# First raw-engine version of the five-layer graph network with residual layer norms: edge sums, node updates, and the semaphore protocol across all five engines

A Trainium2 kernel in raw Bass, reviewed for correctness before it was run.

## The reference

~~~python
import numpy as np
import jax
import jax.numpy as jnp
def _softmax(x, axis=-1):
    return jax.nn.softmax(x, axis=axis)
def _gelu(x):
    return jax.nn.gelu(x, approximate=True)
def _silu(x):
    return jax.nn.silu(x)
def _sigmoid(x):
    return jax.nn.sigmoid(x)
def _layernorm(x, axis=-1, eps=1e-05):
    m = jnp.mean(x, axis=axis, keepdims=True)
    v = jnp.var(x, axis=axis, keepdims=True)
    return (x - m) / jnp.sqrt(v + eps)
def _scatter_add(tgt, idx, src, axis=0):
    return tgt.at[idx].add(src)
def _segment_sum(src, seg, n):
    return jax.ops.segment_sum(src, seg, n)
kernel_name = 'mk_gnn_resnorm_d2_gnn_r8_c187a4'
def setup_inputs(seed: int=0):
    np.random.seed(seed)
    _w = jnp.asarray
    def _rec_inputs():
        import jax
        import jax.numpy as jnp
        _gk = jax.random.key(seed)
        x = -0.000202 + 1 * jax.random.normal(jax.random.fold_in(_gk, 1), (12500, 64), jnp.float32)
        src = jax.random.randint(jax.random.fold_in(_gk, 2), (200000,), 0, 12500, jnp.int32)
        dst = jax.random.randint(jax.random.fold_in(_gk, 3), (200000,), 0, 12500, jnp.int32)
        _o = jnp.argsort(dst, stable=True)
        src = src[_o]
        dst = dst[_o]
        edge_attr_16 = -5.3897e-05 + 0.999841 * jax.random.normal(jax.random.fold_in(_gk, 11), (200000, 16), jnp.float32)
        return (x, src, dst, edge_attr_16)
    x, src, dst, edge_attr_16 = _rec_inputs()
    def _L0_gnn_setup():
        import jax, jax.numpy as jnp
        import numpy as np
        N, E, D, ED, H, O = (12500, 200000, 64, 16, 64, 64)
        key = jax.random.key(seed)
        ks = jax.random.split(key, 8)
        fan_in = 2 * D + ED
        s = 1.0 / np.sqrt(fan_in)
        return {'x': jax.random.normal(ks[0], (N, D), dtype=jnp.float32), 'edge_attr': jax.random.normal(ks[1], (E, ED), dtype=jnp.float32), 'edge_index': jax.random.randint(ks[2], (2, E), 0, N, dtype=jnp.int32), 'W1': jax.random.normal(ks[3], (fan_in, H), dtype=jnp.float32) * s, 'b1': jnp.zeros((H,), dtype=jnp.float32), 'W2': jax.random.normal(ks[4], (2 * H + ED, H), dtype=jnp.float32) * s, 'b2': jnp.zeros((H,), dtype=jnp.float32), 'W3': jax.random.normal(ks[5], (2 * H + ED, O), dtype=jnp.float32) * s, 'b3': jnp.zeros((O,), dtype=jnp.float32)}
    _L0_gnn_all = _L0_gnn_setup()
    _L0_gnn_in = {k: v for k, v in _L0_gnn_all.items() if k in ('W1', 'b1', 'W2', 'b2', 'W3', 'b3')}
    del _L0_gnn_all
    def _L1_gnn_setup():
        import jax, jax.numpy as jnp
        import numpy as np
        N_NODES = 12500
        N_EDGES = 200000
        D = 64
        def _gcn_conv(x, W, b, src, dst, norm, n_nodes):
            h = x @ W
            msgs = h[src] * norm[:, None]
            out = jax.ops.segment_sum(msgs, dst, num_segments=n_nodes)
            return out + b
        key = jax.random.key(seed)
        ks = jax.random.split(key, 6)
        x = jax.random.normal(ks[0], (N_NODES, D), dtype=jnp.float32)
        edge_index = jax.random.randint(ks[1], (2, N_EDGES), 0, N_NODES, dtype=jnp.int64)
        W1 = jax.random.normal(ks[2], (D, D), dtype=jnp.float32) / np.sqrt(D)
        b1 = jax.random.normal(ks[3], (D,), dtype=jnp.float32) * 0.02
        W2 = jax.random.normal(ks[4], (D, D), dtype=jnp.float32) / np.sqrt(D)
        b2 = jax.random.normal(ks[5], (D,), dtype=jnp.float32) * 0.02
        return {'x': x, 'edge_index': edge_index, 'W1': W1, 'b1': b1, 'W2': W2, 'b2': b2}
    _L1_gnn_all = _L1_gnn_setup()
    _L1_gnn_in = {k: v for k, v in _L1_gnn_all.items() if k in ('W1', 'b1', 'W2', 'b2')}
    del _L1_gnn_all
    return {'x': x, 'src': src, 'dst': dst, 'edge_attr_16': edge_attr_16, 'L0_gnn_W1': _L0_gnn_in['W1'], 'L0_gnn_b1': _L0_gnn_in['b1'], 'L0_gnn_W2': _L0_gnn_in['W2'], 'L0_gnn_b2': _L0_gnn_in['b2'], 'L0_gnn_W3': _L0_gnn_in['W3'], 'L0_gnn_b3': _L0_gnn_in['b3'], 'L1_gnn_W1': _L1_gnn_in['W1'], 'L1_gnn_b1': _L1_gnn_in['b1'], 'L1_gnn_W2': _L1_gnn_in['W2'], 'L1_gnn_b2': _L1_gnn_in['b2']}
def reference(x, src, dst, edge_attr_16, L0_gnn_W1, L0_gnn_b1, L0_gnn_W2, L0_gnn_b2, L0_gnn_W3, L0_gnn_b3, L1_gnn_W1, L1_gnn_b1, L1_gnn_W2, L1_gnn_b2):
    import jax
    import jax.numpy as jnp
    def _L0_gnn_ref(x, edge_attr, edge_index, W1, b1, W2, b2, W3, b3):
        import jax, jax.numpy as jnp
        import numpy as np
        N, E, D, ED, H, O = (12500, 200000, 64, 16, 64, 64)
        src = edge_index[0]
        dst = edge_index[1]
        n_nodes = x.shape[0]
        def conv(h, W, b):
            m = jnp.concatenate([h[dst], h[src], edge_attr], axis=1) @ W + b
            return jax.ops.segment_sum(m, dst, num_segments=n_nodes)
        h = jax.nn.relu(conv(x, W1, b1))
        h = jax.nn.relu(conv(h, W2, b2))
        return conv(h, W3, b3)
    def _L1_gnn_ref(x, edge_index, W1, b1, W2, b2):
        import jax, jax.numpy as jnp
        import numpy as np
        N_NODES = 12500
        N_EDGES = 200000
        D = 64
        def _gcn_conv(x, W, b, src, dst, norm, n_nodes):
            h = x @ W
            msgs = h[src] * norm[:, None]
            out = jax.ops.segment_sum(msgs, dst, num_segments=n_nodes)
            return out + b
        n = x.shape[0]
        loop = jnp.arange(n, dtype=edge_index.dtype)
        src = jnp.concatenate([edge_index[0], loop])
        dst = jnp.concatenate([edge_index[1], loop])
        deg = jax.ops.segment_sum(jnp.ones_like(src, dtype=x.dtype), dst, num_segments=n)
        dinv = jax.lax.rsqrt(deg)
        norm = dinv[src] * dinv[dst]
        h = _gcn_conv(x, W1, b1, src, dst, norm, n)
        h = jax.nn.relu(h)
        out = _gcn_conv(h, W2, b2, src, dst, norm, n)
        return out
    edge_index = jnp.stack([src, dst])
    x = _layernorm(x + _L0_gnn_ref(x, edge_attr_16, edge_index, L0_gnn_W1, L0_gnn_b1, L0_gnn_W2, L0_gnn_b2, L0_gnn_W3, L0_gnn_b3), axis=-1)
    x = _layernorm(x + _L1_gnn_ref(x, edge_index, L1_gnn_W1, L1_gnn_b1, L1_gnn_W2, L1_gnn_b2), axis=-1)
    return x
_drawn_inputs = setup_inputs
def setup_inputs(seed=0):
    import zlib
    import numpy as np
    out = dict(_drawn_inputs(seed))
    spreads = {'L0_gnn_b1': (0.0, 0.1), 'L0_gnn_b2': (0.0, 0.575), 'L0_gnn_b3': (0.0, 2.0)}
    factors = {'L1_gnn_b1': 4.618, 'L1_gnn_b2': 3.348}
    for name, (base, spread) in spreads.items():
        noise = np.random.default_rng([zlib.crc32(name.encode()), seed]).standard_normal(out[name].shape)
        drawn = base * np.exp(spread * noise) if base else spread * noise
        out[name] = jnp.asarray(drawn.astype(out[name].dtype))
    for name, factor in factors.items():
        out[name] = (out[name] * factor).astype(out[name].dtype)
    return out
~~~

## The kernel

A first version; none has passed the check yet.

The kernel runs three edge-attributed graph convolutions and two GCN layers, with both residual layer norms, in one program. Sorted edges are taken in groups of 1024: source rows are gathered by index, a one-hot of the destination offset turns the segment sum into eight accumulating matmuls, and the 128-node window is added into a resident sum, with a fallback for groups that span more than one window. Node updates run on transposed batches of 448 nodes. A second copy of the features in partitions 64–127 supplies each node's own term, and the results go to DRAM tables that the next layer gathers from. All ordering is by hand-written semaphores, double-buffered by parity.

~~~python
from contextlib import ExitStack
import concourse.bass as bass
from concourse import mybir
F32 = mybir.dt.float32
I32 = mybir.dt.int32
ALU = mybir.AluOpType
ACT = mybir.ActivationFunctionType
AX = mybir.AxisListType
LAYERS = 5
LN1, GCN1, LN2 = 2, 3, 4
def bass_gnn_resnorm(nc, x, src, dst, edge_attr, W, b, out):
    N, D = x.shape
    E, ED = edge_attr.shape
    P = 128
    TILES = 8
    GROUP = TILES * P
    GROUPS = -(-E // GROUP)
    GROUPS += GROUPS % 2
    WINDOW = 128
    WINDOWS = -(-N // WINDOW)
    FULL = E // GROUP
    TAIL = (E - FULL * GROUP) // TILES
    assert FULL == GROUPS - 1 and TAIL * TILES + FULL * GROUP == E
    TURN = 112
    TURNS = 4
    BATCH = TURN * TURNS
    BATCHES = -(-N // BATCH)
    assert BATCHES % 2 == 0 and BATCH <= 512
    NODES = max(BATCHES * BATCH, N - 1 + WINDOW, WINDOWS * WINDOW)
    EXTRA = ED + 1
    HELD = D + EXTRA
    SLOT = 96
    EPS = 1e-5
    with ExitStack() as ctx:
        def sb(name, shape, dt=F32):
            return ctx.enter_context(nc.sbuf_tensor(name, shape, dt))
        def pb(name):
            return ctx.enter_context(nc.psum_tensor(name, [P, 512], F32))
        def sem(name):
            return ctx.enter_context(nc.semaphore(name))
        table_a = nc.dram_tensor("table_a", (BATCHES * BATCH, D), F32).ap()
        table_b = nc.dram_tensor("table_b", (BATCHES * BATCH, D), F32).ap()
        least_dram = nc.dram_tensor("least_dram", (1, GROUPS), F32).ap()
        wide_dram = nc.dram_tensor("wide_dram", (1, GROUPS), F32).ap()
        tables = [x, table_a, table_b, table_a, table_b]
        sums_own = sb("sums_own", [P, NODES])
        edge_deg = sb("edge_deg", [P, NODES])
        resid = sb("resid", [P, BATCHES * BATCH])
        src_all = sb("src_all", [P, GROUPS * TILES], I32)
        near = sb("near", [P, GROUPS, TILES])
        least_all = sb("least_all", [P, GROUPS])
        least_row = sb("least_row", [1, GROUPS], I32)
        wide_row = sb("wide_row", [1, GROUPS], I32)
        index = [sb(f"index{k}", [P, TILES], I32) for k in range(2)]
        gathered = sb("gathered", [P, 2, TILES, SLOT])
        edge_in = sb("edge_in", [P, 2, TILES * ED])
        onehot = sb("onehot", [P, 2, TILES, WINDOW])
        far = sb("far", [P, 2, TILES])
        far_onehot = sb("far_onehot", [P, TILES, WINDOW])
        count = sb("count", [P, WINDOW])
        count_far = sb("count_far", [P, WINDOW])
        count_i = sb("count_i", [P, P], I32)
        ident = sb("ident", [P, P])
        center = sb("center", [D, 2 * D])
        mean = sb("mean", [D, 2 * D])
        deg_row = sb("deg_row", [EXTRA, 2 * D])
        weights = sb("weights", [P, LAYERS, 2 * D])
        edge_w = sb("edge_w", [EXTRA, 3, 2 * D])
        bias = sb("bias", [P, 2])
        zeros = sb("zeros", [D, 1])
        shift = sb("shift", [P, 2])
        turned = sb("turned", [TURN, 2, TURNS, D])
        stages = sb("stages", [P, 3, 2, BATCH])
        r_stage, q_stage, d_stage = (stages[:, n, :, :] for n in range(3))
        h_stage = sb("h_stage", [D, 2, BATCH])
        by_group = resid[0:GROUPS // 2, 0:2 * GROUP].bitcast(I32)
        by_group_f = resid[0:GROUPS // 2, 2 * GROUP:4 * GROUP]
        bounds = resid[0:GROUPS // 2, 4 * GROUP:4 * GROUP + 6]
        dst_i = edge_deg[:, 0:GROUPS * TILES].bitcast(I32)
        dst_f = edge_deg[:, GROUPS * TILES:2 * GROUPS * TILES]
        x_in = stages[0:TURN, :, :, :].rearrange("p n k c -> p (n k c)")[:, 0:2 * TURNS * 2 * D]
        x_in = x_in.rearrange("p (k q h d) -> p k q h d", k=2, q=TURNS, h=2)
        row_f = h_stage[0:1, 0, 0:2 * GROUPS].rearrange("o (k g) -> o k g", k=2)
        window = [pb(f"window{k}") for k in range(2)]
        side = [pb(f"side{k}") for k in range(2)]
        conv = [pb(f"conv{k}") for k in range(2)]
        turn = [pb(f"turn{k}") for k in range(2)]
        names = ("src_in dst_in group_in weights_in const const_i cleared prep least_out least_in "
                 "near_ready index_ready edge_ready onehot_ready summed added group_done "
                 "far_onehot far_summed far_added x_turned resid_ready deg_ready conv_ready "
                 "own_ready cleared_sums result_ready centered squared variance dinv_ready "
                 "new_resid scaled turned_ready rows_ready row_done halves rstd_ready edge_added sums_done own_first far_prep deg_root var_root passages").split()
        S = {n: sem(n) for n in names}
        landed = [[sem(f"landed{k}_{j}") for j in range(TILES)] for k in range(2)]
        edge_landed = [sem(f"edge_landed{k}") for k in range(2)]
        x_landed = [sem(f"x_landed{k}") for k in range(2)]
        stored = [sem(f"stored{k}") for k in range(2)]
        def before(layer, layers=range(LAYERS)):
            return BATCHES * sum(1 for other in layers if other < layer)
        def reach(eng, s, value):
            if not (isinstance(value, int) and value <= 0):
                eng.wait_ge(s, value)
        def reach_alone(eng, s, value):
            if not (isinstance(value, int) and value <= 0):
                eng.wait_ge(s, value)
                if not isinstance(value, int):
                    eng.sem_inc(S["passages"], 1)
        def rounds(eng, body, start, stop):
            with eng.Fori(start, stop) as it:
                body(it)
        X_ROUNDS = BATCHES // 2
        SUM_ROUNDS = GROUPS // 2
        assert X_ROUNDS < SUM_ROUNDS
        block = ctx.enter_context(nc.Block())
        def cols(batch):
            return bass.ds(batch * BATCH, BATCH)
        @block.sync
        def _(sp):
            sp.wait_ge(S["cleared"], 3)
            full, tail = FULL * GROUP, TAIL
            for host, held, s in ((src, src_all, "src_in"), (dst, dst_i, "dst_in")):
                sp.dma_start(held[:, 0:FULL * TILES].rearrange("p (g j) -> p g j", j=TILES),
                             host[0:full].rearrange("(g p j) -> p g j", p=P, j=TILES)).then_inc(S[s], 16)
                sp.dma_start(held[0:tail, FULL * TILES:GROUPS * TILES],
                             host[full:E].rearrange("(p j) -> p j", j=TILES)).then_inc(S[s], 16)
            pairs = GROUPS // 2
            sp.dma_start(by_group[0:pairs - 1, :],
                         dst[0:(pairs - 1) * 2 * GROUP].rearrange("(p e) -> p e", p=pairs - 1)).then_inc(S["group_in"], 16)
            sp.dma_start(by_group[pairs - 1:pairs, 0:E - (pairs - 1) * 2 * GROUP],
                         dst[(pairs - 1) * 2 * GROUP:E].rearrange("(p e) -> p e", p=1)).then_inc(S["group_in"], 16)
            sp.wait_ge(S["prep"], 7)
            sp.dma_start(least_dram.rearrange("o (p k) -> (o p) k", k=2), bounds[:, 0:2]).then_inc(S["least_out"], 16)
            sp.dma_start(wide_dram.rearrange("o (p k) -> (o p) k", k=2), bounds[:, 4:6]).then_inc(S["least_out"], 16)
            sp.wait_ge(S["least_out"], 32)
            sp.dma_start(least_all[:, :], least_dram.to_broadcast((P, GROUPS))).then_inc(S["least_in"], 16)
            sp.dma_start(row_f[:, 0, :], least_dram).then_inc(S["least_in"], 16)
            sp.dma_start(row_f[:, 1, :], wide_dram).then_inc(S["least_in"], 16)
            n = 0
            for layer in range(LAYERS):
                for half in range(2):
                    c = slice(half * D, (half + 1) * D)
                    if layer < GCN1:
                        parts = ((weights[0:D, layer, c], W[layer][D:2 * D, :]),
                                 (weights[D:2 * D, layer, c], W[layer][0:D, :]),
                                 (edge_w[0:ED, layer, c], W[layer][2 * D:2 * D + ED, :]),
                                 (edge_w[ED:EXTRA, layer, c], b[layer].rearrange("(o d) -> o d", o=1)))
                    else:
                        parts = ((weights[0:D, layer, c], W[layer]), (weights[D:2 * D, layer, c], W[layer]),
                                 (bias[half * D:half * D + D, layer - GCN1:layer - GCN1 + 1],
                                  b[layer].rearrange("(d o) -> d o", o=1)))
                    for to, of in parts:
                        sp.dma_start(to, of).then_inc(S["weights_in"], 16)
                        n += 1
            assert n == WEIGHT_LOADS
            def attributes(g, k, rows):
                reach(sp, S["edge_ready"], g - 1)
                first = g * GROUP
                sp.dma_start(edge_in[0:rows, k, :],
                             edge_attr[bass.ds(first, rows * TILES), :].rearrange("(p j) d -> p (j d)", j=TILES)
                             ).then_inc(edge_landed[k], 16)
            def nodes_of(batch, k, count):
                reach(sp, S["x_turned"], batch - 1)
                whole, rest = divmod(count, TURN)
                for half in range(2):
                    of = x[bass.ds(batch * BATCH, whole * TURN), :].rearrange("(q p) d -> p q d", p=TURN)
                    sp.dma_start(x_in[:, k, 0:whole, half, :], of).then_inc(x_landed[k], 16)
                    if rest:
                        sp.dma_start(x_in[0:rest, k, whole, half, :], x[N - rest:N, :]).then_inc(x_landed[k], 16)
            def x_round(it):
                for k in range(2):
                    batch = it * 2 + k
                    nodes_of(batch, k, min(BATCH, N - batch * BATCH) if isinstance(it, int) else BATCH)
                    attributes(batch, k, P)
            def edge_round(it):
                for k in range(2):
                    g = it * 2 + k
                    attributes(g, k, TAIL if isinstance(it, int) and g == FULL else P)
            x_round(0)
            rounds(sp, x_round, 1, X_ROUNDS - 1)
            x_round(X_ROUNDS - 1)
            rounds(sp, edge_round, X_ROUNDS, SUM_ROUNDS - 1)
            edge_round(SUM_ROUNDS - 1)
            for layer in range(LAYERS):
                def store(it):
                    for k in range(2):
                        batch = it * 2 + k
                        reach(sp, S["rows_ready"], before(layer) + batch + 1)
                        if layer < LAYERS - 1:
                            to = tables[layer + 1][cols(batch), :].rearrange("(q p) d -> p q d", p=TURN)
                            sp.dma_start(to, turned[:, k, :, :]).then_inc(stored[k], 16)
                        elif not isinstance(it, int) or (batch + 1) * BATCH <= N:
                            to = out[cols(batch), :].rearrange("(q p) d -> p q d", p=TURN)
                            sp.dma_start(to, turned[:, k, :, :]).then_inc(stored[k], 16)
                        else:
                            whole = (N - batch * BATCH) // TURN
                            first = batch * BATCH
                            rest = N - first - whole * TURN
                            sp.dma_start(out[first:first + whole * TURN, :].rearrange("(q p) d -> p q d", p=TURN),
                                         turned[:, k, 0:whole, :]).then_inc(stored[k], 16)
                            sp.dma_start(out[N - rest:N, :], turned[0:rest, k, whole, :]).then_inc(stored[k], 16)
                rounds(sp, store, 0, BATCHES // 2 - 1)
                store(BATCHES // 2 - 1)
            sp.wait_ge(stored[0], 16 * LAYERS * BATCHES // 2)
            sp.wait_ge(stored[1], 16 * (LAYERS * BATCHES // 2 + 1))
        @block.gpsimd
        def _(pool):
            pool.memset(src_all[:, :], 0).then_inc(S["cleared"], 1)
            pool.iota(count_i[:, :], pattern=[[1, P]], base=0, channel_multiplier=0).then_inc(S["const_i"], 1)
            pool.wait_ge(S["const"], 1)
            pool.iota(count_i[:, :], pattern=[[1, P]], base=0, channel_multiplier=-1).then_inc(S["const_i"], 1)
            pool.wait_ge(S["const"], 2)
            pool.iota(count_i[0:D, :], pattern=[[0, 2], [1, D]], base=0, channel_multiplier=-1).then_inc(S["const_i"], 1)
            pool.wait_ge(S["const"], 3)
            pool.iota(count_i[0:EXTRA, :], pattern=[[0, P]], base=0, channel_multiplier=1).then_inc(S["const_i"], 1)
            for layer in range(LAYERS):
                first = layer * GROUPS
                if layer:
                    for k in range(2):
                        pool.wait_ge(stored[k], 16 * layer * BATCHES // 2)
                    pool.wait_ge(S["cleared_sums"], layer * BATCHES)
                    pool.wait_ge(S["own_ready"], layer * BATCHES)
                def gather(it):
                    for k in range(2):
                        reach_alone(pool, S["index_ready"], first + it * 2 + k + 1)
                        for j in range(TILES):
                            pool.indirect_dma_start(
                                out=gathered[:, k, j, 0:D], out_offset=None, in_=tables[layer],
                                in_offset=bass.IndirectOffsetOnAxis(ap=index[k][:, j:j + 1], axis=0),
                            ).then_inc(landed[k][j], 16)
                rounds(pool, gather, 0, SUM_ROUNDS)
                if layer < LAYERS - 1:
                    def clear(it):
                        for k in range(2):
                            batch = it * 2 + k
                            reach_alone(pool, S["conv_ready"], before(layer) + batch + 1)
                            pool.tensor_copy(sums_own[0:D, cols(batch)], zeros[:, :].to_broadcast((D, BATCH))).then_inc(S["cleared_sums"], 1)
                            if layer == LN1:
                                reach(pool, S["halves"], before(layer, (0, LN1, LN2)) + batch + 1)
                                reach_alone(pool, S["new_resid"], batch + 1)
                                pool.tensor_tensor(sums_own[D:2 * D, cols(batch)], resid[D:2 * D, cols(batch)],
                                                   edge_deg[D:2 * D, cols(batch)], ALU.mult).then_inc(S["own_ready"], 1)
                            if layer == GCN1:
                                reach_alone(pool, S["squared"], before(layer, (LN1, GCN1, LN2)) + batch + 1)
                                pool.tensor_tensor(sums_own[D:2 * D, cols(batch)], q_stage[D:2 * D, k, :],
                                                   edge_deg[D:2 * D, cols(batch)], ALU.mult).then_inc(S["own_ready"], 1)
                    rounds(pool, clear, 0, BATCHES // 2)
        @block.scalar
        def _(act):
            act.wait_ge(S["src_in"], 32)
            act.wait_ge(S["const"], 10)
            for layer in range(LAYERS):
                first = layer * GROUPS
                def feed(it):
                    for k in range(2):
                        g = it * 2 + k
                        reach_alone(act, S["group_done"], first + g - 1)
                        act.copy(index[k][:, :], src_all[:, bass.ds(g * TILES, TILES)]).then_inc(S["index_ready"], 1)
                        if layer == 0:
                            reach(act, edge_landed[k], it * 16 + 16)
                            act.copy(gathered[:, k, :, D:D + ED],
                                     edge_in[:, k, :].rearrange("p (j d) -> p j d", d=ED)).then_inc(S["edge_ready"], 1)
                feed(0)
                rounds(act, feed, 1, SUM_ROUNDS)
                def rows(it):
                    for k in range(2):
                        batch = it * 2 + k
                        n = before(layer) + batch
                        if layer < LN1:
                            reach(act, S["conv_ready"], n + 1)
                            reach(act, S["turned_ready"], n - 1)
                            act.activation(h_stage[:, k, :], conv[k][0:D, 0:BATCH], ACT.Relu).then_inc(S["result_ready"], 1)
                        if layer in (LN1, LN2):
                            reach(act, S["centered"], before(layer, (LN1, LN2)) + batch + 1)
                            reach(act, S["rstd_ready"], before(layer, (LN1, LN2)) + batch - 1)
                            act.activation(q_stage[0:D, k, :], window[k][0:D, 0:BATCH], ACT.Square).then_inc(S["squared"], 1)
                        if layer == LN1:
                            reach(act, S["result_ready"], n - 1)
                            reach(act, S["dinv_ready"], batch + 1)
                            act.activation(d_stage[:, k, :], conv[k][:, 0:BATCH], ACT.Sqrt,
                                           bias=shift[:, 0:1]).then_inc(S["deg_root"], 1)
                        if layer == GCN1:
                            reach(act, S["scaled"], before(layer, (LN1, GCN1, LN2)) + batch + 1)
                            reach(act, S["result_ready"], n - 1)
                            reach(act, S["own_ready"], n - 1)
                            act.activation(q_stage[:, k, :], r_stage[:, k, :], ACT.Relu,
                                           bias=bias[:, 0:1]).then_inc(S["squared"], 1)
                    if layer in (LN1, LN2):
                        for k in range(2):
                            reach(act, S["variance"], before(layer, (LN1, LN2)) + it * 2 + k + 1)
                            act.activation(q_stage[:, k, :], side[k][:, 0:BATCH], ACT.Sqrt,
                                           bias=shift[:, 1:2]).then_inc(S["var_root"], 1)
                    for k in range(2):
                        batch = it * 2 + k
                        n = before(layer) + batch
                        reach(act, S["turned_ready"], n + 1)
                        reach(act, stored[k], (layer * BATCHES // 2 + it) * 16)
                        act.copy(turned[:, k, :, :].rearrange("p q d -> p (q d)"),
                                 turn[k][0:TURN, 0:TURNS * D]).then_inc(S["rows_ready"], 1)
                act.wait_ge(S["weights_in"], 16 * WEIGHT_LOADS)
                rows(0)
                rounds(act, rows, 1, BATCHES // 2)
        @block.vector
        def _(dve):
            dve.memset(dst_i[:, :], -1).then_inc(S["cleared"], 1)
            dve.memset(by_group, -1).then_inc(S["cleared"], 1)
            dve.wait_ge(S["const_i"], 1)
            dve.tensor_copy(count[:, :], count_i[:, 0:WINDOW]).then_inc(S["const"], 1)
            dve.wait_ge(S["const_i"], 2)
            dve.tensor_scalar(ident[:, :], count_i[:, :], 0.0, None, ALU.is_equal).then_inc(S["const"], 1)
            dve.wait_ge(S["const_i"], 3)
            dve.tensor_scalar(center[:, :], count_i[0:D, :], 0.0, -1.0 / D, ALU.is_equal, ALU.add).then_inc(S["const"], 1)
            dve.wait_ge(S["const_i"], 4)
            dve.tensor_scalar(deg_row[:, :], count_i[0:EXTRA, :], float(ED), None, ALU.is_equal).then_inc(S["const"], 1)
            dve.memset(mean[:, :], 1.0 / D).then_inc(S["const"], 1)
            dve.memset(zeros[:, :], 0.0).then_inc(S["const"], 1)
            dve.memset(shift[:, 0:1], 1.0).then_inc(S["const"], 1)
            dve.memset(shift[:, 1:2], EPS).then_inc(S["const"], 1)
            dve.memset(gathered[:, :, :, D + ED:HELD], 1.0).then_inc(S["const"], 1)
            dve.memset(sums_own[:, :], 0.0).then_inc(S["const"], 1)
            pair = "p (k e) -> p k e"
            dve.wait_ge(S["group_in"], 32)
            dve.tensor_copy(by_group_f, by_group).then_inc(S["prep"], 1)
            dve.wait_ge(S["prep"], 1)
            dve.tensor_reduce(bounds[:, 2:4], by_group_f.rearrange(pair, k=2), AX.X, ALU.max).then_inc(S["prep"], 1)
            held = by_group.bitcast(F32)
            dve.tensor_scalar(held, by_group_f, 0.0, float(N), ALU.is_lt, ALU.mult).then_inc(S["prep"], 1)
            dve.wait_ge(S["prep"], 3)
            dve.tensor_tensor(held, held, by_group_f, ALU.add).then_inc(S["prep"], 1)
            dve.wait_ge(S["prep"], 4)
            dve.tensor_reduce(bounds[:, 0:2], held.rearrange(pair, k=2), AX.X, ALU.min).then_inc(S["prep"], 1)
            dve.wait_ge(S["prep"], 5)
            dve.tensor_tensor(bounds[:, 2:4], bounds[:, 2:4], bounds[:, 0:2], ALU.subtract).then_inc(S["prep"], 1)
            dve.wait_ge(S["prep"], 6)
            dve.tensor_scalar(bounds[:, 4:6], bounds[:, 2:4], float(WINDOW), None, ALU.is_ge).then_inc(S["prep"], 1)
            dve.wait_ge(S["least_in"], 48)
            dve.tensor_copy(least_row[:, :], row_f[:, 0, :]).then_inc(S["row_done"], 1)
            dve.tensor_copy(wide_row[:, :], row_f[:, 1, :]).then_inc(S["row_done"], 1)
            dve.wait_ge(S["dst_in"], 32)
            dve.tensor_copy(dst_f, dst_i).then_inc(S["near_ready"], 1)
            dve.wait_ge(S["near_ready"], 1)
            dve.tensor_tensor(near[:, :, :], dst_f.rearrange("p (g j) -> p g j", j=TILES),
                              least_all[:, :].unsqueeze(2).to_broadcast((P, GROUPS, TILES)),
                              ALU.subtract).then_inc(S["near_ready"], 1)
            dve.wait_ge(S["near_ready"], 2)
            dve.memset(edge_deg[:, :], 0.0).then_inc(S["near_ready"], 1)
            dve.wait_ge(S["near_ready"], 3)
            def of_group(targets, g):
                return targets[:, bass.ds(g, 1), :].rearrange("p o j -> p (o j)")
            def spread(targets):
                return targets.unsqueeze(2).to_broadcast((P, TILES, WINDOW))
            def each(row):
                return row.unsqueeze(1).to_broadcast((P, TILES, WINDOW))
            def take_x(batch, k):
                reach(dve, S["x_turned"], batch + 1)
                dve.tensor_scalar(resid[:, cols(batch)], conv[k][:, 0:BATCH], 0.0, None,
                                  ALU.add).then_inc(S["resid_ready"], 1)
            for layer in range(LAYERS):
                first = layer * GROUPS
                def build(g, k):
                    reach(dve, S["group_done"], first + g - 1)
                    dve.tensor_tensor(onehot[:, k, :, :], each(count[:, :]), spread(of_group(near, g)),
                                      ALU.is_equal).then_inc(S["onehot_ready"], 1)
                def add_at(bank, at, done, edge_done):
                    where = bass.ds(at, WINDOW)
                    dve.tensor_tensor(sums_own[0:D, where], bank[0:D, 0:WINDOW], sums_own[0:D, where],
                                      ALU.add).then_inc(done, 1)
                    if layer == 0:
                        dve.tensor_tensor(edge_deg[0:EXTRA, where], bank[D:HELD, 0:WINDOW],
                                          edge_deg[0:EXTRA, where], ALU.add).then_inc(edge_done, 1)
                def add(g, k):
                    reach(dve, S["summed"], first + g + 1)
                    reach(dve, S["added"], first + g)
                    if layer == 0:
                        reach(dve, S["edge_added"], g)
                    at = dve.value_load(least_row[0:1, bass.ds(g, 1)], min_val=0, max_val=N - 1)
                    add_at(window[k], at, S["added"], S["edge_added"])
                    wide = dve.value_load(wide_row[0:1, bass.ds(g, 1)], min_val=0, max_val=1)
                    with dve.If(wide > 0):
                        reach(dve, S["added"], first + g + 1)
                        if layer == 0:
                            reach(dve, S["edge_added"], g + 1)
                        dve.tensor_scalar(far[:, 0, :], of_group(near, g), least_all[:, bass.ds(g, 1)], 1.0,
                                          ALU.add, ALU.add).then_inc(S["far_prep"], 1)
                        dve.tensor_scalar(far[:, 1, :], of_group(near, g), float(WINDOW), None,
                                          ALU.is_ge).then_inc(S["far_prep"], 1)
                        dve.tensor_scalar(count_far[:, :], count[:, :], 1.0, None, ALU.add).then_inc(S["far_prep"], 1)
                        dve.wait_ge(S["far_prep"], 3)
                        dve.tensor_tensor(far[:, 0, :], far[:, 0, :], far[:, 1, :], ALU.mult).then_inc(S["far_prep"], 1)
                        dve.wait_ge(S["far_prep"], 4)
                        steps = 3 if layer == 0 else 2
                        dve.sem_inc(S["far_added"], steps)
                        with dve.Fori(0, WINDOWS) as w:
                            dve.wait_ge(S["far_added"], w * steps + steps)
                            dve.tensor_tensor(far_onehot[:, :, :], each(count_far[:, :]), spread(far[:, 0, :]),
                                              ALU.is_equal).then_inc(S["far_onehot"], 1)
                            dve.wait_ge(S["far_summed"], w + 1)
                            dve.tensor_scalar(count_far[:, :], count_far[:, :], float(WINDOW), None,
                                              ALU.add).then_inc(S["far_added"], 1)
                            add_at(side[0], w * WINDOW, S["far_added"], S["far_added"])
                        dve.wait_ge(S["far_added"], steps * (WINDOWS + 1))
                        reach(dve, S["group_done"], first + g + 1)
                        dve.sem_clear(S["far_added"])
                        dve.sem_clear(S["far_summed"])
                        dve.sem_clear(S["far_prep"])
                if layer:
                    dve.wait_ge(S["cleared_sums"], layer * BATCHES)
                def sum_round(it, with_x=False):
                    for k in range(2):
                        g = it * 2 + k
                        build(g, k)
                        if with_x:
                            take_x(g, k)
                        if not (isinstance(g, int) and g == 0):
                            add(g - 1, 1 - k)
                sum_round(0, with_x=layer == 0)
                if layer == 0:
                    rounds(dve, lambda it: sum_round(it, with_x=True), 1, X_ROUNDS)
                rounds(dve, sum_round, X_ROUNDS if layer == 0 else 1, SUM_ROUNDS)
                add(GROUPS - 1, 1)
                dve.wait_ge(S["added"], first + GROUPS)
                if layer == 0:
                    dve.wait_ge(S["edge_added"], GROUPS)
                dve.sem_inc(S["sums_done"], 1)
                def node(it):
                    ks = [(k, it * 2 + k) for k in range(2)]
                    if layer == 0:
                        for k, batch in ks:
                            reach(dve, S["deg_ready"], batch + 1)
                            dve.tensor_scalar(edge_deg[D:2 * D, cols(batch)], side[k][D:2 * D, 0:BATCH], 0.0, None,
                                              ALU.add).then_inc(S["halves"], 1)
                            dve.tensor_tensor(sums_own[D:2 * D, cols(batch)], side[k][D:2 * D, 0:BATCH],
                                              resid[D:2 * D, cols(batch)], ALU.mult).then_inc(S["own_first"], 1)
                            reach(dve, S["halves"], batch + 1)
                    for k, batch in ks:
                        n = before(layer) + batch
                        reach(dve, S["conv_ready"], n + 1)
                        if layer < LN1:
                            dve.scalar_tensor_tensor(out=sums_own[D:2 * D, cols(batch)], in0=conv[k][D:2 * D, 0:BATCH],
                                                     scalar=0.0, in1=edge_deg[D:2 * D, cols(batch)],
                                                     op0=ALU.max, op1=ALU.mult).then_inc(S["own_ready"], 1)
                        if layer in (LN1, LN2):
                            reach(dve, S["centered"], before(layer, (LN1, LN2)) + batch - 1)
                        if layer == LN1:
                            dve.tensor_tensor(r_stage[:, k, :], conv[k][:, 0:BATCH], resid[:, cols(batch)],
                                              ALU.add).then_inc(S["scaled"], 1)
                        if layer == GCN1:
                            reach(dve, S["squared"], before(layer, (LN1, GCN1, LN2)) + batch - 1)
                            dve.tensor_tensor(r_stage[:, k, :], conv[k][:, 0:BATCH], edge_deg[:, cols(batch)],
                                              ALU.mult).then_inc(S["scaled"], 1)
                        if layer == LN2:
                            dve.tensor_tensor(d_stage[:, k, :], conv[k][:, 0:BATCH], edge_deg[:, cols(batch)],
                                              ALU.mult).then_inc(S["halves"], 1)
                            reach(dve, S["halves"], before(layer, (0, LN1, LN2)) + batch + 1)
                            dve.scalar_tensor_tensor(out=r_stage[:, k, :], in0=d_stage[:, k, :], scalar=bias[:, 1:2],
                                                     in1=resid[:, cols(batch)], op0=ALU.add,
                                                     op1=ALU.add).then_inc(S["scaled"], 1)
                    if layer == LN1:
                        for k, batch in ks:
                            reach_alone(dve, S["deg_root"], batch + 1)
                            dve.reciprocal(edge_deg[:, cols(batch)], d_stage[:, k, :]).then_inc(S["halves"], 1)
                    for k, batch in ks:
                        n = before(layer) + batch
                        if layer in (LN1, LN2):
                            reach(dve, S["var_root"], before(layer, (LN1, LN2)) + batch + 1)
                            if layer == LN1:
                                reach(dve, S["halves"], before(layer, (0, LN1)) + batch + 1)
                            dve.reciprocal(d_stage[:, k, :], q_stage[:, k, :]).then_inc(S["rstd_ready"], 1)
                            reach(dve, S["rstd_ready"], before(layer, (LN1, LN2)) + batch + 1)
                        if layer == LN1:
                            dve.tensor_tensor(resid[:, cols(batch)], window[k][:, 0:BATCH], d_stage[:, k, :],
                                              ALU.mult).then_inc(S["new_resid"], 1)
                            reach(dve, S["new_resid"], batch + 1)
                            reach(dve, S["halves"], before(layer, (0, LN1, LN2)) + batch + 1)
                            reach(dve, S["turned_ready"], n - 1)
                            dve.tensor_tensor(h_stage[:, k, :], resid[0:D, cols(batch)], edge_deg[0:D, cols(batch)],
                                              ALU.mult).then_inc(S["result_ready"], 1)
                        if layer == GCN1:
                            reach(dve, S["squared"], before(layer, (LN1, GCN1, LN2)) + batch + 1)
                            reach(dve, S["turned_ready"], n - 1)
                            dve.tensor_tensor(h_stage[:, k, :], q_stage[0:D, k, :], edge_deg[0:D, cols(batch)],
                                              ALU.mult).then_inc(S["result_ready"], 1)
                        if layer == LN2:
                            reach(dve, S["turned_ready"], n - 1)
                            dve.tensor_tensor(h_stage[:, k, :], window[k][0:D, 0:BATCH], d_stage[0:D, k, :],
                                              ALU.mult).then_inc(S["result_ready"], 1)
                node(0)
                rounds(dve, node, 1, BATCHES // 2)
        @block.tensor
        def _(pe):
            pe.wait_ge(S["const"], 10)
            pe.wait_ge(S["row_done"], 2)
            def turn_x(it, batch, k):
                last = isinstance(it, int) and (batch + 1) * BATCH > N
                reach(pe, x_landed[k], it * 32 + (64 if last else 32))
                reach(pe, S["resid_ready"], batch - 1)
                for q in range(TURNS):
                    ins = pe.transpose(conv[k][:, q * TURN:(q + 1) * TURN],
                                       x_in[:, k, q, :, :].rearrange("p h d -> p (h d)"), ident[0:TURN, 0:TURN])
                ins.then_inc(S["x_turned"], 1)
            for layer in range(LAYERS):
                first = layer * GROUPS
                rows = HELD if layer == 0 else D
                def sum_round(it, with_x=False):
                    for k in range(2):
                        g = it * 2 + k
                        if with_x:
                            turn_x(it, g, k)
                        reach(pe, S["onehot_ready"], first + g + 1)
                        reach(pe, S["added"], first + g - 1)
                        if layer == 0:
                            reach(pe, S["edge_added"], g - 1)
                        if layer == 0:
                            reach(pe, S["edge_ready"], g + 1)
                        for j in range(TILES):
                            reach(pe, landed[k][j], (layer * GROUPS // 2 + it) * 16 + 16)
                            ins = pe.matmul(window[k][0:rows, 0:WINDOW], gathered[:, k, j, 0:rows],
                                            onehot[:, k, j, :], start=(j == 0), stop=(j == TILES - 1))
                        ins.then_inc(S["summed"], 1)
                        wide = pe.value_load(wide_row[0:1, bass.ds(g, 1)], min_val=0, max_val=1)
                        with pe.If(wide > 0):
                            with pe.Fori(0, WINDOWS) as w:
                                pe.wait_ge(S["far_onehot"], w + 1)
                                for j in range(TILES):
                                    ins = pe.matmul(side[0][0:rows, 0:WINDOW], gathered[:, k, j, 0:rows],
                                                    far_onehot[:, j, :], start=(j == 0), stop=(j == TILES - 1))
                                ins.then_inc(S["far_summed"], 1)
                            pe.wait_ge(S["far_summed"], WINDOWS)
                            pe.sem_clear(S["far_onehot"])
                        reach(pe, S["summed"], first + g + 1)
                        pe.sem_inc(S["group_done"], 1)
                sum_round(0, with_x=layer == 0)
                if layer == 0:
                    rounds(pe, lambda it: sum_round(it, with_x=True), 1, X_ROUNDS - 1)
                    sum_round(X_ROUNDS - 1, with_x=True)
                rounds(pe, sum_round, X_ROUNDS if layer == 0 else 1, SUM_ROUNDS)
                pe.wait_ge(S["weights_in"], 16 * WEIGHT_LOADS)
                pe.wait_ge(S["sums_done"], layer + 1)
                pe.wait_ge(S["resid_ready"], BATCHES)
                if layer:
                    pe.wait_ge(S["own_ready"], before(layer))
                    pe.wait_ge(S["result_ready"], before(layer))
                def node(it):
                    ks = [(k, it * 2 + k) for k in range(2)]
                    if layer == 0:
                        for k, batch in ks:
                            reach(pe, S["halves"], batch - 1)
                            reach_alone(pe, S["own_first"], batch - 1)
                            pe.matmul(side[k][:, 0:BATCH], deg_row[:, :], edge_deg[0:EXTRA, cols(batch)],
                                      start=True, stop=True).then_inc(S["deg_ready"], 1)
                    for k, batch in ks:
                        n = before(layer) + batch
                        if layer == 0:
                            reach(pe, S["own_first"], batch + 1)
                        if layer < LN1:
                            reach(pe, S["result_ready"], n - 1)
                            reach(pe, S["own_ready"], n - 1)
                        if layer == LN1:
                            reach(pe, S["halves"], before(layer, (0, LN1, LN2)) + batch - 1)
                        if layer in (GCN1, LN2):
                            reach(pe, S["scaled"], before(layer, (LN1, GCN1, LN2)) + batch - 1)
                        last = pe.matmul(conv[k][:, 0:BATCH], weights[:, layer, :], sums_own[:, cols(batch)],
                                         start=True, stop=(layer >= GCN1))
                        if layer < GCN1:
                            last = pe.matmul(conv[k][:, 0:BATCH], edge_w[:, layer, :], edge_deg[0:EXTRA, cols(batch)],
                                             start=False, stop=True)
                        last.then_inc(S["conv_ready"], 1)
                    if layer in (LN1, LN2):
                        for k, batch in ks:
                            m = before(layer, (LN1, LN2)) + batch
                            reach(pe, S["scaled"], before(layer, (LN1, GCN1, LN2)) + batch + 1)
                            reach(pe, S["result_ready"], before(layer) + batch - 1)
                            pe.matmul(window[k][:, 0:BATCH], center[:, :], r_stage[0:D, k, :],
                                      start=True, stop=True).then_inc(S["centered"], 1)
                            if layer == LN1:
                                pe.matmul(conv[k][:, 0:BATCH], deg_row[:, :], edge_deg[0:EXTRA, cols(batch)],
                                          start=True, stop=True).then_inc(S["dinv_ready"], 1)
                        for k, batch in ks:
                            m = before(layer, (LN1, LN2)) + batch
                            reach(pe, S["squared"], before(layer, (LN1, GCN1, LN2)) + batch + 1)
                            reach(pe, S["rstd_ready"], m - 1)
                            pe.matmul(side[k][:, 0:BATCH], mean[:, :], q_stage[0:D, k, :],
                                      start=True, stop=True).then_inc(S["variance"], 1)
                    for k, batch in ks:
                        n = before(layer) + batch
                        reach_alone(pe, S["result_ready"], n + 1)
                        reach_alone(pe, S["rows_ready"], n - 1)
                        for q in range(TURNS):
                            ins = pe.transpose(turn[k][0:TURN, q * D:(q + 1) * D], h_stage[:, k, q * TURN:(q + 1) * TURN],
                                               ident[0:D, 0:D])
                        ins.then_inc(S["turned_ready"], 1)
                node(0)
                rounds(pe, node, 1, BATCHES // 2)
WEIGHT_LOADS = 2 * (3 * 4 + 2 * 3)
_INS = ["x", "src", "dst", "edge_attr_16"] + [f"L0_gnn_{n}{i}" for i in (1, 2, 3) for n in "Wb"] \
    + [f"L1_gnn_{n}{i}" for i in (1, 2) for n in "Wb"]
def kernel(**inputs):
    import numpy as _np
    import concourse.bacc as _bacc
    from concourse import mybir as _mybir
    from concourse.bass_utils import run_bass_kernel_spmd as _run
    nc = _bacc.Bacc("TRN2", target_bir_lowering=False, num_devices=1)
    arrays, args = {}, []
    for name in _INS:
        a = _np.ascontiguousarray(inputs[name])
        arrays[f"in_{name}_dram"] = a
        args.append(nc.dram_tensor(f"in_{name}_dram", a.shape, _mybir.dt.from_np(a.dtype), kind="ExternalInput").ap())
    out = nc.dram_tensor("out_dram", inputs["x"].shape, _mybir.dt.float32, kind="ExternalOutput").ap()
    bass_gnn_resnorm(nc, *args[:4], args[4::2], args[5::2], out)
    r = _run(nc, [arrays], core_ids=[0])
    return r.results[0]["out_dram"]
~~~

## The check

The check is the build for the chip, then a run in the instruction-level simulator with its race detector on. The run must end, and the outputs must be finite and agree with the reference within bounds. The ways it can end:

A. it passes
B. a data race: two accesses to the same memory (SBUF, PSUM or DRAM) that nothing orders, a PSUM bank conflict among them
C. a semaphore race: a wait that different increments can meet, or an increment or clear that is not ordered with a wait and can change what the wait sees
D. deadlock or hang: instructions wait on each other for ever, whether the build finds the cycle, the simulator stops, or the run times out
E. NaN or inf turns up in an output or on the way
F. wrong values: finite, but they differ from the reference by more than the check allows
G. a read of memory that was never written or still holds another tile's data, or an access out of bounds
H. the build refuses the kernel: no space, an operand or instruction that the hardware rules do not allow, or a check of the builder such as low-precision accumulation
I. the chip stops the program with an error

## The review, before the run

Constants: GROUPS = 196, FULL = 195, TAIL = 40, BATCHES = 28, WINDOWS = 98, NODES = 12627.

**Space.** The SBUF tensors sum to about 209.8 kB per partition. The Trainium skill's SBUF page leaves about 208 KiB (212,992 bytes) after the descriptor scratch, so about 3 kB remains. PSUM uses exactly eight banks. Semaphores number 67.

**Edge phase.**
- `index[k]`, `gathered` and `onehot` are rewritten only after `group_done >= first + g - 1`. PE raises that after waiting on all eight `landed[k][j]` and on `summed`.
- `window[k]` is rewritten after `added` and, in layer 0, `edge_added` at g-1.
- Successive overlapping adds into `sums_own` wait on `added >= first + g`.
- Each `landed` semaphore has one DMA in flight, and `(layer * GROUPS // 2 + it) * 16 + 16` matches one increment per round.
- The DVE `value_load` of `least_row` is ordered through PE's `row_done` wait and then `summed`.

**Padding.** Padded destinations are -1, so `near` is negative and their one-hot rows are zero. Padded sources are 0, a legal index. Stale `edge_in` rows are finite. Columns 12544–12626 are never re-cleared, but only zeros are ever added there.

**Wide groups.** 1024 edges at a mean degree of 16 cover about 64 nodes. A span of 128 would need a Poisson(2032) draw below 1024, so the `If` bodies and their `sem_clear`s do not run on this data.

**x load.** Batch 27 has 404 rows, three whole turns and 68 more, so four DMAs. PE waits for 13·32 + 64 = 480, which matches. The unwritten part keeps batch 25's finite rows. `x_in` aliases `r_stage` and part of `q_stage`, and its last PE read precedes the first stage write through `x_turned`.

**Overlays.** `by_group` and `bounds` in `resid` are finished before `least_in >= 48`. `dst_i` and `dst_f` are finished before `near_ready >= 2`, which guards the `edge_deg` memset.

**Node phase, LN1 (tightest reuse).**
- `conv[k]` is written, read by DVE (`scaled`), rewritten with the degree (`dinv_ready`), and read by ACT (`deg_root`). The next conv waits for `halves` at 28 + batch - 1, which follows `deg_root`.
- `d_stage` is rewritten by ACT only after `result_ready >= n - 1`.
- `q_stage` is guarded by `rstd_ready`; `window[k]` by `result_ready`; `side[k]` by `rstd_ready`.
- `edge_deg` is inverted only after the matmuls that read it.

**GCN1.** `q_stage` has two readers, DVE and Pool. ACT waits on both `result_ready` and `own_ready`.

**Shared counters.** `own_ready` passes from DVE to Pool after 56, and `result_ready` from ACT to DVE after 56. PE waits for both totals before the layer-2 conv, so increments from two engines cannot mix. `passages` is incremented by four engines but never waited on. `stored[1]` ends at 16·71, as waited.

**PSUM banks.** In layers 0 and 1, ACT reads `conv[k][0:D]` while DVE reads `conv[k][D:2 * D]`. The Trainium skill's PSUM page says different quadrants of one bank may be accessed together. No other pair of engines overlaps on a bank.

**DVE operands.** Every pair of SBUF inputs starts in the same quadrant. The shifted add from `bank[D:HELD]` has one PSUM and one SBUF input.

**Tables.** The a/b alternation is safe: a table is overwritten only after the layer that gathered from it has summed. Pool waits for both `stored` totals before each gather after layer 0.

**Maths.** `center` is I - 1/D and `mean` is 1/D, both duplicated over the two halves. The bias is multiplied by degree in L0 through `edge_w` row 16. `Sqrt` with bias 1 adds the self loop. Everything is fp32, and no square root or reciprocal argument can reach zero or go negative.

**Deadlock.** Following each node body for two trips, every wait points at a previous trip or at an earlier step. No cycle turns up.

**Least trusted.** The untaken wide-group code still has to build (`If`, a nested `Fori`, register-valued waits). `reach_alone` has no stated rule behind where it is used. The SBUF margin is thin, and the two-dimensional `iota` pattern goes into a flat output. These are build risks that reading cannot fully close.

A 50%, B 11%, C 8%, D 8%, E 2%, F 6%, G 3%, H 11%, I 1%

Forecast: A

## The result

The version passed the check.

## Why

No earlier try and no run with a part left out is shown. The pass is the evidence; the reasons below are read from the code.

**Completion before a manual increment.** PE frees a group's buffers with `pe.sem_inc(S["group_done"], 1)`. The line before it is `reach(pe, S["summed"], first + g + 1)`, and `summed` is raised by the last matmul itself. The Trainium skill's PSUM page says that an increment by a sequencer-only instruction does not show that earlier engine work has completed. Without the wait, a gather could refill `gathered` under running matmuls. The same pattern protects the node phase: `dve.wait_ge(S["added"], first + GROUPS)` stands before `dve.sem_inc(S["sums_done"], 1)`.

**Overlapping windows.** Neighbouring groups add into overlapping columns of `sums_own`. `reach(dve, S["added"], first + g)` makes each add wait for the one before. Without it, a read-after-write on one engine would have no semaphore.

**Window bound.** `at` may be N - 1 = 12499, and 12499 + 128 = 12627 is the width given by `N - 1 + WINDOW`. A width of 12544 would be too small: the last 320 edges cover about 20 nodes, so their window starts near 12480 and ends near 12608.

**Several DMAs on one semaphore.** `x_landed[k]` takes two DMAs per batch, and four for batch 27. SP issues batch b only after `reach(sp, S["x_turned"], batch - 1)`, so batch b-2 has been turned, and PE had waited for its full count. Later DMAs therefore cannot fill in for earlier ones. The last wait is 13·32 + 64 = 480.

**Node phase.** Before a new round, PE has waited for `result_ready` of both batches of the old one. That already orders much of the reuse of `conv`, `window` and the stages. Two examples of readers that lie outside this chain and need their own guard follow; the list is not complete.
- In layer 1, DVE reads `conv[k][D:2 * D]` while ACT raises `result_ready` from the lower half. `reach(pe, S["own_ready"], n - 1)` is what holds PE back. Without it, PE could overwrite the bank under the DVE read.
- In GCN1, Pool reads `q_stage[D:2 * D, k, :]`, and PE's chain does not wait for that read within the layer. `reach(act, S["own_ready"], n - 1)` stops ACT from rewriting it. Without it, ACT and Pool race.

**Counters that change owner.** `own_ready` is raised by DVE up to 56, then by Pool. Pool's `pool.wait_ge(S["own_ready"], layer * BATCHES)` and PE's `pe.wait_ge(S["own_ready"], before(layer))` both need 56 before layer 2 can raise it. `result_ready` passes from ACT to DVE behind `pe.wait_ge(S["result_ready"], before(layer))`.

**Numbers.** Padded destinations are -1, so their one-hot rows are zero. `Sqrt` gets deg + 1 or variance + EPS, both positive.

**Not settled.** The build accepted the wide-group branch, but whether any group took it is not shown. By the estimate of about 64 nodes per group, none did, so its behaviour counts as not run. Nothing shows why `reach_alone` adds to `passages`, which nothing waits on, nor whether the check would pass without it. The margin of about 3.2 kB is computed from the shapes; no allocator message is shown.

## On a chip

No chip run or timing is shown. By the estimate above the check's data did not enter the wide-group path, so groups whose destinations differ by 128 or more are unproven, on a chip as in the simulator. Whether the chip's `Sqrt` differs from the simulator's, and whether the error stays within bounds, rests on nothing shown.

## The review in hindsight

The forecast was right. The deciding step was to follow each reused buffer to the wait that frees it, including the second reader in GCN1: "ACT waits on both `result_ready` and `own_ready`." It also checked the two counters that change engines at 56, which was a place where a semaphore race could have arisen.

Two places were thinner than they look. For `x_landed` the review matched the total, 480, but did not say why DMAs of another batch cannot meet the wait; `reach(sp, S["x_turned"], batch - 1)` closes that. For the node phase it listed guards one by one without noting that PE's wait for `result_ready` at the end of each round already covers several of them. Seeing this would have separated the waits that others already cover from those that carry the proof, and shortened the deadlock walk, which it summed up in one general sentence and "No cycle turns up."

The 11% on a build refusal was fair for code that reading could not close, and the build accepted it.

## What to carry to other kernels

In a hand-synchronised kernel, first find a wait that closes each round, then look for readers and writers outside that chain, and check that each has its own guard. Where a sequencer-only instruction such as `sem_inc` announces a producing instruction, check that a wait that covers that instruction, or an explicit drain, stands before it. Where several DMAs share a semaphore, or a counter passes from one engine to another, check that no later increment can be issued before the earlier total has been waited for.
